# Set-up of the constant rows of the attention stack and of the zero tile: one slot filled on the Pool engine, the other three copied by DMA, the zero tile filled on the Vector engine

A Trainium2 kernel in raw Bass, reviewed for correctness before it was run.

## The reference

~~~python
import numpy as np
import jax
import jax.numpy as jnp
def _softmax(x, axis=-1):
    return jax.nn.softmax(x, axis=axis)
def _gelu(x):
    return jax.nn.gelu(x, approximate=True)
def _silu(x):
    return jax.nn.silu(x)
def _sigmoid(x):
    return jax.nn.sigmoid(x)
def _layernorm(x, axis=-1, eps=1e-05):
    m = jnp.mean(x, axis=axis, keepdims=True)
    v = jnp.var(x, axis=axis, keepdims=True)
    return (x - m) / jnp.sqrt(v + eps)
def _scatter_add(tgt, idx, src, axis=0):
    return tgt.at[idx].add(src)
def _segment_sum(src, seg, n):
    return jax.ops.segment_sum(src, seg, n)
kernel_name = 'mk_prb_d1_jaxref_r4_bb6ff9'
def setup_inputs(seed: int=0):
    np.random.seed(seed)
    _w = jnp.asarray
    def _L0_attn_setup():
        import jax, jax.numpy as jnp
        import numpy as np
        EMBED_DIM = 256
        NUM_HEADS = 16
        HEAD_DIM = EMBED_DIM // NUM_HEADS
        R = 8
        ALPHA = 32
        SCALING = ALPHA / R
        def _lora_linear(x, W, b, A, Bm):
            return x @ W.T + b + SCALING * (x @ A.T @ Bm.T)
        key = jax.random.key(seed)
        ks = jax.random.split(key, 12)
        d = EMBED_DIM
        s = 1.0 / np.sqrt(d)
        inp = {'x': jax.random.normal(ks[0], (4, 512, d), dtype=jnp.float32), 'Wq': jax.random.normal(ks[1], (d, d), dtype=jnp.float32) * s, 'bq': jax.random.normal(ks[2], (d,), dtype=jnp.float32) * s, 'Wk': jax.random.normal(ks[3], (d, d), dtype=jnp.float32) * s, 'bk': jax.random.normal(ks[4], (d,), dtype=jnp.float32) * s, 'Wv': jax.random.normal(ks[5], (d, d), dtype=jnp.float32) * s, 'bv': jax.random.normal(ks[6], (d,), dtype=jnp.float32) * s, 'Wo': jax.random.normal(ks[7], (d, d), dtype=jnp.float32) * s, 'bo': jax.random.normal(ks[8], (d,), dtype=jnp.float32) * s, 'Aq': jax.random.normal(ks[9], (R, d), dtype=jnp.float32) * s, 'Bq': jnp.zeros((d, R), dtype=jnp.float32), 'Av': jax.random.normal(ks[10], (R, d), dtype=jnp.float32) * s, 'Bv': jnp.zeros((d, R), dtype=jnp.float32)}
        return inp
    _L0_attn_in = _L0_attn_setup()
    def _L0_ffn_setup():
        import jax, jax.numpy as jnp
        import numpy as np
        EMBED = 256
        NUM_EXPERTS = 8
        TOP_K = 2
        key = jax.random.key(seed)
        ks = jax.random.split(key, 6)
        scale = EMBED ** (-0.5)
        return {'x': jax.random.normal(ks[0], (4, 1024, EMBED), jnp.float32), 'router_w': jax.random.normal(ks[1], (EMBED, NUM_EXPERTS), jnp.float32) * scale, 'router_b': jnp.zeros((NUM_EXPERTS,), jnp.float32), 'we_gate': jax.random.normal(ks[2], (NUM_EXPERTS, EMBED, EMBED), jnp.float32) * scale, 'we_up': jax.random.normal(ks[3], (NUM_EXPERTS, EMBED, EMBED), jnp.float32) * scale, 'we_down': jax.random.normal(ks[4], (NUM_EXPERTS, EMBED, EMBED), jnp.float32) * scale}
    _L0_ffn_in = _L0_ffn_setup()
    _d = {'L0_attn_x': _L0_attn_in['x'], 'L0_attn_Wq': _L0_attn_in['Wq'], 'L0_attn_bq': _L0_attn_in['bq'], 'L0_attn_Wk': _L0_attn_in['Wk'], 'L0_attn_bk': _L0_attn_in['bk'], 'L0_attn_Wv': _L0_attn_in['Wv'], 'L0_attn_bv': _L0_attn_in['bv'], 'L0_attn_Wo': _L0_attn_in['Wo'], 'L0_attn_bo': _L0_attn_in['bo'], 'L0_attn_Aq': _L0_attn_in['Aq'], 'L0_attn_Bq': _L0_attn_in['Bq'], 'L0_attn_Av': _L0_attn_in['Av'], 'L0_attn_Bv': _L0_attn_in['Bv'], 'L0_ffn_router_w': _L0_ffn_in['router_w'], 'L0_ffn_router_b': _L0_ffn_in['router_b'], 'L0_ffn_we_gate': _L0_ffn_in['we_gate'], 'L0_ffn_we_up': _L0_ffn_in['we_up'], 'L0_ffn_we_down': _L0_ffn_in['we_down']}
    _x0 = _d['L0_attn_x']
    _d['L0_attn_x'] = jax.random.normal(jax.random.fold_in(jax.random.key(seed), 1), (8, 512, 256), dtype=_x0.dtype)
    del _x0
    return _d
def reference(L0_attn_x, L0_attn_Wq, L0_attn_bq, L0_attn_Wk, L0_attn_bk, L0_attn_Wv, L0_attn_bv, L0_attn_Wo, L0_attn_bo, L0_attn_Aq, L0_attn_Bq, L0_attn_Av, L0_attn_Bv, L0_ffn_router_w, L0_ffn_router_b, L0_ffn_we_gate, L0_ffn_we_up, L0_ffn_we_down):
    def _L0_attn_ref(x, Wq, bq, Wk, bk, Wv, bv, Wo, bo, Aq, Bq, Av, Bv):
        import jax, jax.numpy as jnp
        import numpy as np
        EMBED_DIM = 256
        NUM_HEADS = 16
        HEAD_DIM = EMBED_DIM // NUM_HEADS
        R = 8
        ALPHA = 32
        SCALING = ALPHA / R
        def _lora_linear(x, W, b, A, Bm):
            return x @ W.T + b + SCALING * (x @ A.T @ Bm.T)
        B, T, C = x.shape
        H, D = (NUM_HEADS, HEAD_DIM)
        q = _lora_linear(x, Wq, bq, Aq, Bq)
        k = x @ Wk.T + bk
        v = _lora_linear(x, Wv, bv, Av, Bv)
        q = q.reshape(B, T, H, D).transpose(0, 2, 1, 3)
        k = k.reshape(B, T, H, D).transpose(0, 2, 1, 3)
        v = v.reshape(B, T, H, D).transpose(0, 2, 1, 3)
        scores = jnp.einsum('bhqd,bhkd->bhqk', q, k) / np.sqrt(D).astype(np.float32)
        weights = jax.nn.softmax(scores, axis=-1)
        out = jnp.einsum('bhqk,bhkd->bhqd', weights, v)
        out = out.transpose(0, 2, 1, 3).reshape(B, T, C)
        return out @ Wo.T + bo
    def _L0_ffn_ref(x, router_w, router_b, we_gate, we_up, we_down):
        import jax, jax.numpy as jnp
        import numpy as np
        EMBED = 256
        NUM_EXPERTS = 8
        TOP_K = 2
        x_shape = x.shape
        x_flat = x.reshape(-1, x_shape[-1])
        num_tokens = x_flat.shape[0]
        router_logits = x_flat @ router_w + router_b
        topk_weights, topk_indices = jax.lax.top_k(router_logits, k=TOP_K)
        topk_weights = jax.nn.softmax(topk_weights, axis=-1)
        token_idx_mesh = jnp.repeat(jnp.arange(num_tokens), TOP_K)
        expert_idx_mesh = topk_indices.reshape(-1)
        sort_permutation = jnp.argsort(expert_idx_mesh)
        sorted_expert_idx = expert_idx_mesh[sort_permutation]
        sorted_token_idx = token_idx_mesh[sort_permutation]
        group_sizes = jnp.bincount(sorted_expert_idx, length=NUM_EXPERTS)
        sorted_tokens = x_flat[sorted_token_idx]
        ff_gate = jax.lax.ragged_dot(sorted_tokens, we_gate, group_sizes)
        ff_up = jax.lax.ragged_dot(sorted_tokens, we_up, group_sizes)
        activated = jax.nn.silu(ff_gate) * ff_up
        ff_out = jax.lax.ragged_dot(activated, we_down, group_sizes)
        sorted_weights = topk_weights.reshape(-1)[sort_permutation]
        ff_out = ff_out * sorted_weights[:, None]
        output_flat = jnp.zeros_like(x_flat).at[sorted_token_idx].add(ff_out)
        return output_flat.reshape(x_shape)
    x = L0_attn_x
    xn = _layernorm(x, axis=-1)
    x = x + _L0_attn_ref(xn, L0_attn_Wq, L0_attn_bq, L0_attn_Wk, L0_attn_bk, L0_attn_Wv, L0_attn_bv, L0_attn_Wo, L0_attn_bo, L0_attn_Aq, L0_attn_Bq, L0_attn_Av, L0_attn_Bv) + _L0_ffn_ref(xn, L0_ffn_router_w, L0_ffn_router_b, L0_ffn_we_gate, L0_ffn_we_up, L0_ffn_we_down)
    return x
_drawn_inputs = setup_inputs
def setup_inputs(seed=0):
    import zlib
    import numpy as np
    out = dict(_drawn_inputs(seed))
    spreads = {'L0_attn_Bq': (0.0, 0.1), 'L0_attn_Bv': (0.0, 0.1), 'L0_ffn_router_b': (0.0, 0.1)}
    factors = {'L0_attn_bq': 4.854, 'L0_attn_bk': 8.0}
    for name, (base, spread) in spreads.items():
        noise = np.random.default_rng([zlib.crc32(name.encode()), seed]).standard_normal(out[name].shape)
        drawn = base * np.exp(spread * noise) if base else spread * noise
        out[name] = jnp.asarray(drawn.astype(out[name].dtype))
    for name, factor in factors.items():
        out[name] = (out[name] * factor).astype(out[name].dtype)
    return out
~~~

## The kernel before

This version passed the check below.

Parts that the change does not touch are left out, as marked.

~~~python
from contextlib import ExitStack
import concourse.bass as bass
from concourse import mybir
P = 128
ALU = mybir.AluOpType
ACT = mybir.ActivationFunctionType
X = mybir.AxisListType.X
F32 = mybir.dt.float32
F32R = mybir.dt.float32r
I32 = mybir.dt.int32
U32 = mybir.dt.uint32
B, T, C = 8, 512, 256
H, D, R = 16, 16, 8
E = 8
NTOK = B * T
TT = T // P
CC = C // P
G = 4
HG = H // G
UNITS = B * G
NS = HG * TT
STEPS = 2 * TT
EPS = 1e-5
LORA_SCALE = 4.0
ZROW = 96
KROWS = 98
REG_TILES = NTOK // P + 1
REG = REG_TILES * P
SLOT_TILES = 2 * NTOK // P + E
SPARE_TILES = E
ROWS = E * REG + SPARE_TILES * P
C_ID, C_TRI, C_ONE = 0, P, 2 * P
C_IOTA = 3 * P
C_BASE = C_IOTA + TT * E
C_THR = C_BASE + TT * E
C_LOW = C_THR + E * 32
C_P = C_LOW + E * E
C_PAD = C_P + 1
C_END = C_PAD + E
PLAN = {
# ... lines 41 to 45 left out
EPI = ["OT", "NT0", "NT1", "WO0", "WO1", "WO2", "WO3"]
LAST_BATCH = {"NT0", "NT1", "WO0", "WO1", "WO2", "WO3"}
KINDS = {"first": 0, "mid": 1, "last": B - 1}
# ... lines 49 to 59 left out
N_FIRST, N_MID, N_LAST = len(listed("first")), len(listed("mid")), len(listed("last"))
# ... lines 61 to 71 left out
def lora_attention_moe(nc, x, wqT, wkT, wvT, woT, bq, bk, bv, bo, aq, bqT, av, bvT, rw, rb, wg, wu, wd, cst, out):
    qk_scr = nc.dram_tensor("qk_scr", [2, H, 2, D, NTOK], F32).ap()
    v_scr = nc.dram_tensor("v_scr", [NTOK, C], F32).ap()
    xg_scr = nc.dram_tensor("xg_scr", [ROWS, C], F32).ap()
    yg_scr = nc.dram_tensor("yg_scr", [SLOT_TILES * P, C], F32).ap()
    tab_scr = nc.dram_tensor("tab_scr", [P, 2], I32).ap()
    ctx = ExitStack()
    with ctx:
        def sb(name, shape, dt=F32):
            return ctx.enter_context(nc.sbuf_tensor(name, shape, dt))
        def sem(name):
            return ctx.enter_context(nc.semaphore(name))
# ... lines 84 to 145 left out
        pad_i = sb("pad_i", [P, E], I32)
        zero_rows = sb("zero_rows", [P, C])
        stack = sb("stack", [P, G, 2, HG * T], F32R)
        v_st = sb("v_st", [P, TT, C])
        v_aug = sb("v_aug", [P, G, TT, HG, 32])
        with nc.sbuf_tensor("wd_lo", [P, E, CC, C], F32R) as wd_lo:
            pass
        probs = sb("probs", [P, 2, HG * T])
        wgu_lo = stack[:, 2:4, :, :].rearrange("p g a n -> p (g a n)").rearrange("p (e k n) -> p e k n", e=E, k=CC)
        staged = v_aug[:, :, :, :, :].rearrange("p g t h d -> p (g t h d)")
        staged_gu = staged[:, 0:CC * 2 * C].rearrange("p (k n) -> p k n", k=CC)
# ... lines 157 to 177 left out
        base_e = consts[:, C_BASE:C_BASE + TT * E].rearrange("p (t e) -> p t e", t=TT)
        s_ps = ctx.enter_context(nc.psum_tensor("s_ps", [P, 4, T], F32))
        st_ps = ctx.enter_context(nc.psum_tensor("st_ps", [P, 2, T], F32))
        o_ps = ctx.enter_context(nc.psum_tensor("o_ps", [P, T], F32))
        misc = ctx.enter_context(nc.psum_tensor("misc", [P, T], F32))
        p_ps, a_xt_ps, v_ps = s_ps[:, 0:2, :], s_ps[:, 2:4, :], st_ps
        rt_ps, rk_ps = o_ps, misc
        prep_ps = [misc, o_ps, p_ps[:, 0, :], p_ps[:, 1, :]]
        gu_ps, dn_ps, xt_ps, ht_ps = s_ps[:, 0:2, :], s_ps[:, 2:4, :], st_ps, [o_ps, misc]
        w_in, staged_in, whi_done, wlo_done = sems("w_in", "staged_in", "whi_done", "wlo_done")
        settled, bvw, setup = sems("settled", "bvw", "setup")
        prep_full, prep_done = sems("prep_full", "prep_done")
        x_ld = sems("x_ld0", "x_ld1")
        ln_chain, guessed, newton_chain, rstd_done, ln_done = sems("ln_chain", "guessed", "newton_chain", "rstd_done", "ln_done")
        axt_full, xnT_done, qk_full, hi_done, lo_done = sems("axt_full", "xnT_done", "qk_full", "hi_done", "lo_done")
        qk_out = sems("qk_out0", "qk_out1")
        v_full, v_copied, v_out = sems("v_full", "v_copied", "v_out")
        rt_full, logits_done, route_chain, route_ready = sems("rt_full", "logits_done", "route_chain", "route_ready")
        rk_full, row_done, rank_chain, egap_done, pos_ready = sems("rk_full", "row_done", "rank_chain", "egap_done", "pos_ready")
        scattered, ct_full = sems("scattered", "ct_full")
        tab_chain, tab_ready, tab_out, tab_in, rows_ready = sems("tab_chain", "tab_ready", "tab_out", "tab_in", "rows_ready")
        halves_set, zeroed, pad_out, spare_out = sems("halves_set", "zeroed", "pad_out", "spare_out")
        xg_in = [sem(f"xg_in{s}") for s in range(4)]
        y_out = sems("y_out0", "y_out1")
        rows_in, ones_in, xlo_done, hlo_done = sems("rows_in", "ones_in", "xlo_done", "hlo_done")
        xt_full, xgT_done, gu_full, th_done, hg_chain, h_done = sems("xt_full", "xgT_done", "gu_full", "th_done", "hg_chain", "h_done")
        ht_full, hT_done, dn_full, y_done = sems("ht_full", "hT_done", "dn_full", "y_done")
        misc_full, misc_free = sems("misc_full", "misc_free")
        stack_in = [sem(f"stack_in{g}") for g in range(G)]
        max_in = [sem(f"max_in{g}") for g in range(G)]
        s_full, max_done, st_full, exp_done = sems("s_full", "max_done", "st_full", "exp_done")
        av_done, vst_in, vaug_done, osb_ready = sems("av_done", "vst_in", "vaug_done", "osb_ready")
        mt_chain, ot_chain = sems("mt_chain", "ot_chain")
        posg_done, wg_done, yb_in, comb_chain, comb_done = sems("posg_done", "wg_done", "yb_in", "comb_chain", "comb_done")
        res_in, res_out = sems("res_in", "res_out")
        N_W = 15
        LO_SLOTS = (2, 3)
        STACK_DMAS = 5
        SETUPS = 2 * (G - len(LO_SLOTS))
        NEWTON = 3
        LN_LINKS, NEWTON_LINKS = TT + 4, 4 * NEWTON
        ROUTE_LINKS, RANK_LINKS = 10, 5
        COMB_LINKS = 3
        TABLE_LINKS = 13
        block = ctx.enter_context(nc.Block())
        def chain(eng, signal, start):
            n = [0]
            def link(ins):
                n[0] += 1
                ins.then_inc(signal, 1)
                eng.wait_ge(signal, start + n[0])
            return link, n
        def settle(eng):
            eng.sem_inc(settled, 1)
        def wait_if(eng, signal, value):
            if not isinstance(value, int) or value > 0:
                eng.wait_ge(signal, value)
        def projections(eng, body):
            body(0, 0, 3)
            with eng.Fori(0, (B - 4) // 2) as i:
                body(2 * i + 1, 1, 3)
                body(2 * i + 2, 0, 3)
            for a in range(B - 3, B):
                body(a, a % 2, min(3, B - 1 - a))
        def slot_tiles(eng, step):
            for s in (-2, -1, 0, 1):
                step(s, s // 2, s)
            turns = (SLOT_TILES - 4) // 8
            with eng.Fori(0, turns) as i:
                for c in range(2, 10):
                    step(8 * i + c, 4 * i + c // 2, c)
            for s in range(8 * turns + 2, SLOT_TILES + 1):
                step(s, s // 2, s)
        def batches(eng, body):
            body(0, "first")
            with eng.Fori(1, B - 1) as b:
                body(b, "mid")
# ... lines 255 to 258 left out
        def _(sp):
            def load_x(a, s):
                sp.dma_start(x_in[:, s, :, :], rows_of(x, a)).then_inc(x_ld[s], 16)
            def store_qk(a, m):
                sp.wait_ge(lo_done, 4 * a + (m + 1))
                settle(sp)
                for part, src in ((0, qk_hi), (1, qk_lo)):
                    sp.dma_start(qk_scr[m % 2, 8 * (m // 2):8 * (m // 2) + 8, part, :, bass.ds(a * T, T)],
                                 src[:, m % 2, :].bitcast(F32)).then_inc(qk_out[m % 2], 16)
            def load_stack(a, g):
                cols, hs = bass.ds(a * T, T), slice(HG * g, HG * g + HG)
                q_pair = qk_scr[0, hs, :, :, cols].rearrange("h l d n -> (l d) h n")
                k_pair = qk_scr[1, hs, :, :, cols].rearrange("h l d n -> (l d) h n")
                k_hi, k_lo = (qk_scr[1, hs, p, :, cols].rearrange("h d n -> d h n") for p in (0, 1))
                for row, j, src in ((0, 0, q_pair), (32, 0, q_pair), (0, 1, k_pair), (32, 1, k_lo), (48, 1, k_hi)):
                    dst = stack[row:row + src.shape[0], g, j, :].bitcast(F32).rearrange("p (h n) -> p h n", h=HG)
                    sp.dma_start(dst, src).then_inc(stack_in[g], 16)
            def load_max(b, g, freed):
                sp.wait_ge(misc_free, freed)
                for row, src in ((ZROW, nmax_hi), (ZROW + 1, nmax_lo)):
                    sp.dma_start(stack[row:row + 1, g, 0, :].bitcast(F32).rearrange("p (r q) -> p r q", r=NS),
                                 src[:, :].bitcast(F32)).then_inc(max_in[g], 16)
            load_x(0, 0)
            sp.dma_start(consts[:, :], cst).then_inc(w_in, 16)
            for dst, src in ((wq_s, wqT), (wk_s, wkT), (wv_s, wvT), (wo_s, woT), (rw_s, rw)):
                sp.dma_start(dst[:, :, :], src.rearrange("(k p) n -> p k n", p=P)).then_inc(w_in, 16)
            for dst, src in ((aq_s, aq), (bqT_s, bqT), (av_s, av), (bvT_s, bvT), (bv_s, bv), (bo_row, bo), (rb_row, rb)):
                sp.dma_start(dst[:, :], src).then_inc(w_in, 16)
            sp.dma_start(bias_qk[:, 0, :], bq).then_inc(w_in, 16)
            sp.dma_start(bias_qk[:, 1, :], bk).then_inc(w_in, 16)
            load_x(1, 1)
            sp.wait_ge(ln_done, TT)
            load_x(2, 0)
            sp.wait_ge(zeroed, 1)
            for k in range(SPARE_TILES):
                sp.dma_start(xg_scr[E * REG + k * P:E * REG + (k + 1) * P, :], zero_rows[:, :]).then_inc(spare_out, 16)
            def expert_weights(e):
                wait_if(sp, wlo_done, e)
                settle(sp)
                for src, dst in ((wg, staged_gu[:, :, 0:C]), (wu, staged_gu[:, :, C:2 * C]), (wd, staged_d)):
                    sp.dma_start(dst, src[bass.ds(e, 1), :, :].rearrange("e (k p) n -> p (e k) n", p=P)).then_inc(staged_in, 16)
            def load_table():
                sp.wait_ge(tab_ready, 1)
                sp.dma_start(tab_scr, tab_i[:, :]).then_inc(tab_out, 16)
                sp.wait_ge(tab_out, 16)
                sp.dma_start(tab_row[:, :], tab_scr.rearrange("(o p) c -> o (p c)", o=1)).then_inc(tab_in, 16)
            def project(a, s, more):
                expert_weights(a)
                sp.wait_ge(v_copied, 2 * a + 2)
                settle(sp)
                sp.dma_start(rows_of(v_scr, a), v_out_st[:, :, :]).then_inc(v_out, 16)
                for m in range(4):
                    store_qk(a, m)
                    if m == 1 and more == 3:
                        sp.wait_ge(ln_done, TT * a + 2 * TT)
                        settle(sp)
                        load_x(a + 3, 1 - s)
                    if m == 1 and more == 0:
                        sp.wait_ge(setup, SETUPS)
                        for q in range(2):
                            sp.wait_ge(qk_out[q], 64 * (B - 1))
                        load_stack(0, 0)
                        load_table()
            projections(sp, project)
            sp.wait_ge(v_out, 16 * B)
            for s in range(2):
                sp.wait_ge(qk_out[s], 64 * B)
            sp.wait_ge(tab_in, 16)
            sp.wait_ge(spare_out, 16 * SPARE_TILES)
            sp.wait_ge(scattered, 16 * 2 * TT * B)
            sp.wait_ge(pad_out, 16 * E)
            xg_t = xg_scr.rearrange("(n p) c -> n p c", p=P)
            def load_xg(s, c):
                n = sp.value_load(tab_row[0:1, bass.ds(2 * s, 1)], min_val=0, max_val=ROWS // P - 1)
                wait_if(sp, xt_full, s - 3)
                sp.dma_start(xg[:, c % 4, :], xg_t[bass.ds(n, 1), :, :].rearrange("o p c -> (o p) c")).then_inc(xg_in[c % 4], 16)
            def expert_step(s, half, c):
                if c == -2:
                    for k in range(2):
                        load_xg(k, k)
                if c + 4 < SLOT_TILES:
                    load_xg(s + 4, c + 4)
                if c == -2:
                    load_max(0, 0, 1)
                    load_stack(0, 1)
                if c >= 1:
                    sp.wait_ge(y_done, s)
                    sp.dma_start(yg_scr[bass.ds(P * s - P, P), :], yt[:, (c - 1) % 2, :]).then_inc(y_out[(c - 1) % 2], 16)
            slot_tiles(sp, expert_step)
            def load_v(b):
                wait_if(sp, vaug_done, G * b)
                if not isinstance(b, int):
                    settle(sp)
                sp.dma_start(v_st[:, :, :], rows_of(v_scr, b)).then_inc(vst_in, 16)
            def load_res(d):
                wait_if(sp, res_out, 16 * d)
                if not isinstance(d, int):
                    settle(sp)
                sp.dma_start(res, rows_of(x, d)).then_inc(res_in, 16)
            def store_out(d, freed):
                sp.wait_ge(misc_free, freed)
                if not isinstance(d, int):
                    settle(sp)
                sp.dma_start(rows_of(out, d), res).then_inc(res_out, 16)
            sp.wait_ge(gu_full, SLOT_TILES)
            for g in LO_SLOTS:
                for rows, j in ((slice(64, ZROW), slice(0, 2)), (slice(ZROW, KROWS), slice(1, 2))):
                    sp.dma_start(stack[rows, g, j, :].bitcast(F32), stack[rows, 0, j, :].bitcast(F32)).then_inc(rows_in, 16)
                load_stack(0, g)
            load_v(0)
            sp.wait_ge(dn_full, SLOT_TILES)
            for s in range(2):
                sp.wait_ge(y_out[s], 16 * (SLOT_TILES // 2))
            def attention(b, kind):
                if kind != "first":
                    sp.wait_ge(st_full, NS * G * b)
                    settle(sp)
                    load_stack(b, 3)
                else:
                    load_res(0)
                def max_of_next(g):
                    load_max(b if g < 3 else b + 1, (g + 1) % G, misc_before(b, kind, g, "MT") + 1)
                def next_stack(g):
                    sp.wait_ge(st_full, NS * G * b + NS * (g + 1))
                    settle(sp)
                    load_stack(b + 1, g)
                max_of_next(0)
                if kind != "last":
                    load_v(b + 1)
                    next_stack(0)
                max_of_next(1)
                if kind != "last":
                    next_stack(1)
                if kind != "first":
                    store_out(b - 1, misc_before(b, kind, 1, "WO3") + 1)
                max_of_next(2)
                if kind != "last":
                    next_stack(2)
                    if kind != "first":
                        load_res(b)
                    max_of_next(3)
                elif kind != "first":
                    load_res(b)
            batches(sp, attention)
            store_out(B - 1, misc_before(0, "epi", 0, "WO3") + 1)
            sp.wait_ge(res_out, 16 * B)
        @block.tensor
        def _(pe):
# ... lines 407 to 481 left out
            def score(v, g, k):
                j, t = k // TT, k % TT
                wait_if(pe, max_done, NS * v + (k - 3))
                pe.matmul(s_ps[:, k % 4, :], stack[0:ZROW, g, 0, T * j + P * t:T * j + P * t + P],
                          stack[0:ZROW, g, 1, T * j:T * j + T], start=True, stop=True).then_inc(s_full, 1)
            pe.wait_ge(row_done, B)
            pe.wait_ge(lo_done, 4 * B)
# ... lines 489 to 533 left out
            def down(s, c):
                e = expert_of(c)
                pe.wait_ge(hT_done, s + 1)
                pe.wait_ge(hlo_done, s + 1)
                wait_if(pe, y_done, s - 1)
                product(dn_ps[:, c % 2, 0:C], hidT[:, c % 2, :, :], wd_hi, wd_lo, e).then_inc(dn_full, 1)
            def expert_step(s, half, c):
                if c + 2 < SLOT_TILES:
                    transpose_tile(s + 2, half, c + 2)
                if 0 <= c + 1 < SLOT_TILES:
                    gate_up(s + 1, c + 1)
                if 0 <= c < SLOT_TILES:
                    transpose_hidden(s, c)
                if c >= 1:
                    down(s - 1, c - 1)
            load_expert(0, 0)
            slot_tiles(pe, expert_step)
            def score_t(u, g, n):
                t, j = n // HG, n % HG
                wait_if(pe, exp_done, NS * u + (n - 1))
                pe.matmul(st_ps[:, n % 2, :], stack[0:KROWS, g, 1, T * j + P * t:T * j + P * t + P],
                          stack[0:KROWS, g, 0, T * j:T * j + T], start=True, stop=True).then_inc(st_full, 1)
            def attend(w, g, t, half):
                if t == 0 and half == 0:
                    pe.wait_ge(vaug_done, w + 1)
                    wait_if(pe, osb_ready, w)
                pe.wait_ge(exp_done, NS * w + HG * (t + 1))
                n = T // 2 * half
                for j in range(HG):
                    last = pe.matmul(o_ps[32 * j:32 * j + 32, n:n + T // 2], v_aug[:, g, t, j, :],
                                     probs[:, t % 2, T * j + n:T * j + n + T // 2],
                                     start=(t == 0 and half == 0), stop=(t == TT - 1 and half == 1), tile_position=(0, 32 * j))
                if half == 1:
                    last.then_inc(av_done, 1)
            pe.wait_ge(y_done, SLOT_TILES)
            pe.wait_ge(hlo_done, SLOT_TILES)
            pe.wait_ge(h_done, SLOT_TILES)
            pe.wait_ge(stack_in[1], 16 * STACK_DMAS)
            for k in range(NS):
                score(1, 1, k)
            pe.wait_ge(rows_in, 16 * 2 * len(LO_SLOTS))
            def attention(b, kind):
                for g in range(G):
                    u = G * b + g
                    ahead = kind != "last" or g < 2
                    for i in range(STEPS):
                        if i == 0:
                            pe.wait_ge(max_in[g], 32 * b + 32)
                            if ahead:
                                a = b if g < 2 else b + 1
                                pe.wait_ge(stack_in[(g + 2) % G], 16 * STACK_DMAS * a + 16 * STACK_DMAS)
                        for q in range(2):
                            score_t(u, g, 2 * i + q)
                            if ahead:
                                score(u + 2, (g + 2) % G, 2 * i + q)
                            if q == 0 and i >= 2:
                                attend(u, g, i // 2 - 1, i % 2)
                            elif q == 0 and (kind != "first" or g > 0):
                                attend(u - 1, (g - 1) % G, TT - 1, i)
                        for name in uses(kind, g, i):
                            use(b, kind, g, name)
            batches(pe, attention)
            for half in range(2):
                attend(UNITS - 1, G - 1, TT - 1, half)
            for name in EPI:
                use(0, "epi", 0, name)
        @block.scalar
        def _(act):
            def copy_xnT(a, s):
                wait_if(act, rt_full, a - 1)
                for k in range(CC):
                    act.wait_ge(axt_full, 2 * a + (k + 1))
                    act.copy(xnT[:, s, k, :], a_xt_ps[:, k, :]).then_inc(xnT_done, 1)
            def weight_exp(a):
                act.wait_ge(route_ready, a + 1)
                act.activation(egap[:, :], gap[:, :], ACT.Exp).then_inc(egap_done, 1)
            def zero_pads():
                act.wait_ge(zeroed, 1)
                act.wait_ge(tab_ready, 1)
                rows = [act.value_load(pad_i[0:1, e:e + 1], min_val=e * REG, max_val=e * REG + NTOK) for e in range(E)]
                for row in rows:
                    act.dma_start(xg_scr[bass.ds(row, P), :], zero_rows[:, :]).then_inc(pad_out, 16)
            def project(a, s, more):
                wait_if(act, v_out, 16 * a)
# ... lines 618 to 687 left out
        def _(dve):
# ... lines 689 to 778 left out
                    last = dve.tensor_tensor(dst[:, bass.ds(a, 1), :, :].rearrange("p e k n -> p (e k) n"), src,
                                             hi[:, bass.ds(a, 1), :, :].rearrange("p e k n -> p (e k) n").bitcast(F32), ALU.subtract)
                last.then_inc(wlo_done, 1)
            def table():
                link, n = chain(dve, tab_chain, 0)
                dve.wait_ge(ct_full, 1)
                link(dve.tensor_copy(count[:, :], rt_ps[:, 0:E]))
                link(dve.tensor_tensor(over[:, :, :], count[:, :].unsqueeze(2).to_broadcast([P, E, 32]),
                                       consts[:, C_THR:C_THR + E * 32].rearrange("p (e j) -> p e j", e=E), ALU.is_gt))
                link(dve.tensor_reduce(tiles_of[:, :], over[:, :, :], X, ALU.add))
                link(dve.tensor_tensor(low[:, :, :], tiles_of[:, :].unsqueeze(1).to_broadcast([P, E, E]),
                                       consts[:, C_LOW:C_LOW + E * E].rearrange("p (e j) -> p e j", e=E), ALU.mult))
                link(dve.tensor_reduce(ends[:, :], low[:, :, :], X, ALU.add))
                pcol = consts[:, C_P:C_P + 1]
                link(dve.tensor_scalar(past[:, :], ends[:, :], pcol, None, ALU.is_le))
                link(dve.tensor_tensor(pastn[:, :], past[:, :], tiles_of[:, :], ALU.mult))
                dve.tensor_reduce(t_e[:, :], past[:, :], X, ALU.add)
                link(dve.tensor_reduce(t_s[:, :], pastn[:, :], X, ALU.add))
                link(dve.tensor_scalar(t_o[:, :], t_e[:, :], float(REG_TILES), pcol, ALU.mult, ALU.add))
                link(dve.tensor_tensor(tab_f[:, 0:1], t_o[:, :], t_s[:, :], ALU.subtract))
                dve.tensor_scalar(tab_f[:, 1:2], t_e[:, :], float(E - 1), None, ALU.min)
                link(dve.tensor_scalar(tab_f[:, 0:1], tab_f[:, 0:1], float(ROWS // P - 1), None, ALU.min))
                link(dve.tensor_tensor(pad_f[:, :], count[:, :], consts[:, C_PAD:C_PAD + E], ALU.add))
                link(dve.tensor_copy(pad_i[:, :], pad_f[:, :]))
                dve.tensor_copy(tab_i[:, :], tab_f[:, :]).then_inc(tab_ready, 1)
                assert n[0] == TABLE_LINKS, n
            def output_rows():
                link, n = chain(dve, tab_chain, TABLE_LINKS)
                link(dve.tensor_tensor(shift[:, :], ends[:, :], tiles_of[:, :], ALU.subtract))
                link(dve.tensor_scalar(shift[:, :], shift[:, :], float(P), None, ALU.mult))
                link(dve.tensor_tensor(shift[:, :], shift[:, :], consts[:, C_BASE:C_BASE + E], ALU.subtract))
                link(dve.tensor_tensor(is_e[:, :, :], e_all[:, :, :].rearrange("p t c -> p (t c)").unsqueeze(2).to_broadcast([P, B * TT * 2, E]),
                                       consts[:, C_IOTA:C_IOTA + E].unsqueeze(1).to_broadcast([P, B * TT * 2, E]), ALU.is_equal))
                link(dve.tensor_tensor(is_e[:, :, :], is_e[:, :, :], shift[:, :].unsqueeze(1).to_broadcast([P, B * TT * 2, E]), ALU.mult))
                link(dve.tensor_reduce(moved[:, :], is_e[:, :, :], X, ALU.add))
                link(dve.tensor_tensor(moved[:, :], moved[:, :], pos_all[:, :, :].rearrange("p t c -> p (t c)"), ALU.add))
                dve.tensor_copy(y_row[:, :], moved[:, :]).then_inc(rows_ready, 1)
            dve.memset(seen[:, :], 0.0)
            dve.memset(three_halves[:, :], 1.5).then_inc(halves_set, 1)
            moments_of(0, 0)
            normalise(0, 0)
            dve.wait_ge(w_in, 16 * N_W)
            for k in range(CC):
                last = dve.tensor_scalar(bv_wide[:, k, :], ones, bv_s[:, k:k + 1], None, ALU.mult)
            last.then_inc(bvw, 1)
            for k, w in enumerate((wq_s, wv_s)):
                wf = w[:, :, :].rearrange("p k n -> p (k n)")
                dve.wait_ge(prep_full, k + 1)
                dve.scalar_tensor_tensor(wf, prep_ps[k][:, :], LORA_SCALE, wf, ALU.mult, ALU.add).then_inc(prep_done, 1)
            dve.wait_ge(prep_full, 3)
            dve.tensor_copy(rb_all[:, :, :], prep_ps[2][:, 0:E].unsqueeze(1).to_broadcast([P, TT, E])).then_inc(prep_done, 1)
            dve.wait_ge(prep_full, 4)
            dve.tensor_copy(bo_all[:, :], prep_ps[3][:, 0:C]).then_inc(prep_done, 1)
            moments_of(1, 1)
            projections(dve, project)
            def use(b, kind, g, name):
                n = misc_before(b, kind, g, name) + 1
                if name == "MT":
                    dve.wait_ge(misc_full, n)
                    v = 0 if kind == "start" else G * b + g + 1
                    if kind != "start":
                        dve.wait_ge(max_in[g], 32 * b + 32)
                    dve.tensor_copy(nmax_hi[:, :], misc[0:NS, 0:P]).then_inc(mt_chain, 1)
                    dve.wait_ge(mt_chain, v + 1)
                    dve.tensor_tensor(nmax_lo[:, :], misc[0:NS, 0:P], nmax_hi[:, :].bitcast(F32), ALU.subtract).then_inc(misc_free, 1)
                elif name == "OT":
                    w, gw = (UNITS - 1, G - 1) if kind == "epi" else (G * b + g - 1, (g - 1) % G)
                    o4 = misc[:, :].rearrange("p (t h n) -> p t h n", t=TT, h=HG)
                    dve.wait_ge(misc_full, n)
                    dve.reciprocal(rden[:, :, :, :], o4[:, :, :, D:D + 1]).then_inc(ot_chain, 1)
                    dve.wait_ge(ot_chain, w + 1)
                    dst = on[:, :, D * HG * gw:D * HG * gw + D * HG].rearrange("p t (h d) -> p t h d", h=HG)
                    dve.tensor_tensor(dst, o4[:, :, :, 0:D], rden[:, :, :, :].to_broadcast([P, TT, HG, D]), ALU.mult)\
                       .then_inc(misc_free, 1)
                elif name[0:2] == "WO":
                    t = int(name[2])
                    d = B - 1 if kind == "epi" else b - 1
# ... lines 856 to 889 left out
            for s in range(2):
                dve.wait_ge(y_out[s], 16 * (SLOT_TILES // 2))
            def attention(b, kind):
                for g in range(G):
                    for i in range(STEPS):
                        if kind != "last" or g < 2:
                            maxima(G * b + g + 2, g, 2 * i)
                            maxima(G * b + g + 2, g, 2 * i + 1)
                        for name in uses(kind, g, i):
                            use(b, kind, g, name)
            batches(dve, attention)
            for name in EPI:
                use(0, "epi", 0, name)
        @block.gpsimd
        def _(pool):
            def refine(a, s):
                pool.wait_ge(guessed, a + 1)
                link, n = chain(pool, newton_chain, NEWTON_LINKS * a)
                for k in range(NEWTON):
                    link(pool.tensor_tensor(newton[:, :], rstd[:, s, :], rstd[:, s, :], ALU.mult))
                    link(pool.tensor_tensor(newton[:, :], newton[:, :], half_var[:, s, :], ALU.mult))
                    link(pool.tensor_tensor(newton[:, :], three_halves[:, :], newton[:, :], ALU.subtract))
                    link(pool.tensor_tensor(rstd[:, s, :], rstd[:, s, :], newton[:, :], ALU.mult))
                pool.sem_inc(rstd_done, 1)
                assert n[0] == NEWTON_LINKS, n
            def scatter(a, s):
                pool.wait_ge(pos_ready, a + 1)
                settle(pool)
                for t in range(TT):
                    for c in range(2):
                        pool.indirect_dma_start(xg_scr, bass.IndirectOffsetOnAxis(pos_b[:, t, c:c + 1], 0), xn[:, s, t, :], None)\
                            .then_inc(scattered, 16)
            def project(a, s, more):
                if more >= 2:
                    refine(a + 2, s)
                scatter(a, s)
            pool.wait_ge(halves_set, 1)
            refine(0, 0)
            refine(1, 1)
            for g in range(G - len(LO_SLOTS)):
                pool.memset(stack[64:ZROW, g, :, :].rearrange("p a n -> p (a n)").bitcast(F32), 0.0).then_inc(setup, 1)
                pool.memset(stack[ZROW:KROWS, g, 1, :].bitcast(F32), 1.0).then_inc(setup, 1)
            pool.wait_ge(setup, SETUPS)
            pool.memset(zero_rows[:, :], 0.0).then_inc(zeroed, 1)
            projections(pool, project)
            def place_v(b, g):
                pool.wait_ge(vst_in, 16 * b + 16)
                wait_if(pool, av_done, TT * G * b + (TT * g - 12) if not isinstance(b, int) or b > 0 else 0)
                settle(pool)
                src = v_st[:, :, D * HG * g:D * HG * g + D * HG].rearrange("p t (h d) -> p t h d", h=HG)
                pool.tensor_copy(v_aug[:, g, :, :, 0:D], src).then_inc(vaug_done, 1)
            def gather(b):
                settle(pool)
                pool.tensor_copy(pos_g[:, :], y_row[:, bass.ds(2 * TT * b, 2 * TT)]).then_inc(posg_done, 1)
                pool.tensor_copy(w_g[:, :], w_all[:, bass.ds(TT * b, TT), :].rearrange("p t c -> p (t c)")).then_inc(wg_done, 1)
                pool.wait_ge(posg_done, b + 1)
                settle(pool)
                for k in range(2 * TT):
                    pool.indirect_dma_start(yb[:, k, :], None, yg_scr, bass.IndirectOffsetOnAxis(pos_g[:, k:k + 1], 0))\
                        .then_inc(yb_in, 16)
            def combine(b):
                start = COMB_LINKS * b
                pool.wait_ge(res_in, 16 * b + 16)
                pool.tensor_tensor(res, res, bo_all[:, :].unsqueeze(1).to_broadcast([P, TT, C]), ALU.add).then_inc(comb_chain, 1)
                pool.wait_ge(yb_in, 16 * 2 * TT * b + 16 * 2 * TT)
                pool.wait_ge(wg_done, b + 1)
                pool.wait_ge(comb_chain, start + 1)
                settle(pool)
                pool.tensor_tensor(yb, yb, w_g[:, :].unsqueeze(2).to_broadcast([P, 2 * TT, C]), ALU.mult).then_inc(comb_chain, 1)
                y2 = yb.rearrange("p (t c) n -> p t c n", c=2)
                pool.wait_ge(comb_chain, start + 2)
                settle(pool)
                pool.tensor_tensor(res, res, y2[:, :, 0, :], ALU.add).then_inc(comb_chain, 1)
                pool.wait_ge(comb_chain, start + 3)
                settle(pool)
                last = pool.tensor_tensor(res, res, y2[:, :, 1, :], ALU.add)
                last.then_inc(comb_done, 1)
                pool.wait_ge(comb_done, b + 1)
            pool.wait_ge(wlo_done, E)
            pool.memset(v_aug[:, :, :, :, :].rearrange("p g t h d -> p (g t h) d")[:, :, D:32], 1.0).then_inc(ones_in, 1)
            pool.wait_ge(ones_in, 1)
            for g in range(G - 1):
# ... lines 972 to 985 left out
def _constants():
# ... lines 987 to 991 left out
    c[:, C_IOTA:C_IOTA + TT * E] = np.tile(np.arange(E), TT)
    c[:, C_BASE:C_BASE + TT * E] = np.tile(np.arange(E) * REG, TT)
    c[:, C_THR:C_THR + E * 32] = np.tile(np.arange(32) * P, E)
# ... lines 995 to 998 left out
def kernel(**inputs):
# ... lines 1000 to 1012 left out
    for name, v in given.items():
        arrays[f"in_{name}"] = np.ascontiguousarray(v)
        args.append(nc.dram_tensor(f"in_{name}", v.shape, mybir.dt.from_np(v.dtype), kind="ExternalInput").ap())
    args.append(nc.dram_tensor("out_0", (NTOK, C), F32, kind="ExternalOutput").ap())
# ... lines 1017 to 1020 left out
~~~

## The change

The change shortens the Pool engine's prologue. Only slot 0 of `stack` gets its zero and one rows by memset, and slots 1 to 3 receive them by DMA through a shared helper `fixed_rows(g)`. Slot 1 is copied at the start of the expert phase, and the two slots that hold low weight halves are copied after the last gate/up product, as before. The memset of `zero_rows` moves to the Vector engine, so that the spare-region stores can start sooner.

~~~diff
--- before.py
+++ after.py
@@ -212,9 +212,9 @@
         res_in, res_out = sems("res_in", "res_out")
         N_W = 15
         LO_SLOTS = (2, 3)
         STACK_DMAS = 5
-        SETUPS = 2 * (G - len(LO_SLOTS))
+        SETUPS = 2
         NEWTON = 3
         LN_LINKS, NEWTON_LINKS = TT + 4, 4 * NEWTON
         ROUTE_LINKS, RANK_LINKS = 10, 5
         COMB_LINKS = 3
@@ -296,8 +296,11 @@
                 wait_if(sp, wlo_done, e)
                 settle(sp)
                 for src, dst in ((wg, staged_gu[:, :, 0:C]), (wu, staged_gu[:, :, C:2 * C]), (wd, staged_d)):
                     sp.dma_start(dst, src[bass.ds(e, 1), :, :].rearrange("e (k p) n -> p (e k) n", p=P)).then_inc(staged_in, 16)
+            def fixed_rows(g):
+                for rows, j in ((slice(64, ZROW), slice(0, 2)), (slice(ZROW, KROWS), slice(1, 2))):
+                    sp.dma_start(stack[rows, g, j, :].bitcast(F32), stack[rows, 0, j, :].bitcast(F32)).then_inc(rows_in, 16)
             def load_table():
                 sp.wait_ge(tab_ready, 1)
                 sp.dma_start(tab_scr, tab_i[:, :]).then_inc(tab_out, 16)
                 sp.wait_ge(tab_out, 16)
@@ -339,8 +342,9 @@
                 if c + 4 < SLOT_TILES:
                     load_xg(s + 4, c + 4)
                 if c == -2:
                     load_max(0, 0, 1)
+                    fixed_rows(1)
                     load_stack(0, 1)
                 if c >= 1:
                     sp.wait_ge(y_done, s)
                     sp.dma_start(yg_scr[bass.ds(P * s - P, P), :], yt[:, (c - 1) % 2, :]).then_inc(y_out[(c - 1) % 2], 16)
@@ -361,10 +365,9 @@
                     settle(sp)
                 sp.dma_start(rows_of(out, d), res).then_inc(res_out, 16)
             sp.wait_ge(gu_full, SLOT_TILES)
             for g in LO_SLOTS:
-                for rows, j in ((slice(64, ZROW), slice(0, 2)), (slice(ZROW, KROWS), slice(1, 2))):
-                    sp.dma_start(stack[rows, g, j, :].bitcast(F32), stack[rows, 0, j, :].bitcast(F32)).then_inc(rows_in, 16)
+                fixed_rows(g)
                 load_stack(0, g)
             load_v(0)
             sp.wait_ge(dn_full, SLOT_TILES)
             for s in range(2):
@@ -568,11 +571,12 @@
             pe.wait_ge(y_done, SLOT_TILES)
             pe.wait_ge(hlo_done, SLOT_TILES)
             pe.wait_ge(h_done, SLOT_TILES)
             pe.wait_ge(stack_in[1], 16 * STACK_DMAS)
+            pe.wait_ge(rows_in, 16 * 2)
             for k in range(NS):
                 score(1, 1, k)
-            pe.wait_ge(rows_in, 16 * 2 * len(LO_SLOTS))
+            pe.wait_ge(rows_in, 16 * 2 * (G - 1))
             def attention(b, kind):
                 for g in range(G):
                     u = G * b + g
                     ahead = kind != "last" or g < 2
@@ -813,8 +817,9 @@
                 link(dve.tensor_reduce(moved[:, :], is_e[:, :, :], X, ALU.add))
                 link(dve.tensor_tensor(moved[:, :], moved[:, :], pos_all[:, :, :].rearrange("p t c -> p (t c)"), ALU.add))
                 dve.tensor_copy(y_row[:, :], moved[:, :]).then_inc(rows_ready, 1)
             dve.memset(seen[:, :], 0.0)
+            dve.memset(zero_rows[:, :], 0.0).then_inc(zeroed, 1)
             dve.memset(three_halves[:, :], 1.5).then_inc(halves_set, 1)
             moments_of(0, 0)
             normalise(0, 0)
             dve.wait_ge(w_in, 16 * N_W)
@@ -924,14 +929,12 @@
                     refine(a + 2, s)
                 scatter(a, s)
             pool.wait_ge(halves_set, 1)
             refine(0, 0)
+            pool.memset(stack[64:ZROW, 0, :, :].rearrange("p a n -> p (a n)").bitcast(F32), 0.0).then_inc(setup, 1)
+            pool.memset(stack[ZROW:KROWS, 0, 1, :].bitcast(F32), 1.0).then_inc(setup, 1)
+            pool.wait_ge(setup, SETUPS)
             refine(1, 1)
-            for g in range(G - len(LO_SLOTS)):
-                pool.memset(stack[64:ZROW, g, :, :].rearrange("p a n -> p (a n)").bitcast(F32), 0.0).then_inc(setup, 1)
-                pool.memset(stack[ZROW:KROWS, g, 1, :].bitcast(F32), 1.0).then_inc(setup, 1)
-            pool.wait_ge(setup, SETUPS)
-            pool.memset(zero_rows[:, :], 0.0).then_inc(zeroed, 1)
             projections(pool, project)
             def place_v(b, g):
                 pool.wait_ge(vst_in, 16 * b + 16)
                 wait_if(pool, av_done, TT * G * b + (TT * g - 12) if not isinstance(b, int) or b > 0 else 0)
~~~

## The check

The check is the build for the chip, then a run in the instruction-level simulator with its race detector on. The run must end, and the outputs must be finite and agree with the reference within bounds. The ways it can end:

A. it passes
B. a data race: two accesses to the same memory (SBUF, PSUM or DRAM) that nothing orders, a PSUM bank conflict among them
C. a semaphore race: a wait that different increments can meet, or an increment or clear that is not ordered with a wait and can change what the wait sees
D. deadlock or hang: instructions wait on each other for ever, whether the build finds the cycle, the simulator stops, or the run times out
E. NaN or inf turns up in an output or on the way
F. wrong values: finite, but they differ from the reference by more than the check allows
G. a read of memory that was never written or still holds another tile's data, or an access out of bounds
H. the build refuses the kernel: no space, an operand or instruction that the hardware rules do not allow, or a check of the builder such as low-precision accumulation
I. the chip stops the program with an error

## The review, before the run

**`rows_in`, the place that deserves the least trust.** Before the change, four DMAs incremented it (slots 2 and 3, two each). Its one visible wait asked for the full 64, so completion order did not matter.

Now six DMAs increment it, for a total of 96, and PE waits twice. `pe.wait_ge(rows_in, 16 * 2)` comes before `score(1, 1, k)`, and `16 * 2 * (G - 1)` = 96 comes before the attention loop. The totals agree, so nothing hangs. The first wait is partial, and its 32 is meant to stand for the two DMAs of `fixed_rows(1)`.

SP issues `fixed_rows(1)` at `c == -2` and never waits for it. It issues `fixed_rows(2)` and `fixed_rows(3)` after `sp.wait_ge(gu_full, SLOT_TILES)`. That value comes from PE's gate/up products, none of which depends on `rows_in`. SP's other waits in between (`xt_full`, `y_done`) are not on `rows_in` either.

PE reaches its wait for 32 only after `y_done`, `hlo_done` and `h_done` reach `SLOT_TILES`, which is later than the `gu_full` that releases the other four DMAs. The other four can therefore be outstanding when PE waits. Completions from slots 2 and 3, or a mixture of per-engine increments, can count towards the 32.

Sharing the SP queue does not order them. The Trainium skill's page "DMA: Bandwidth & Descriptors" says completion is not FIFO per issuing engine, and asks for one semaphore per in-flight slot. `stack_in[1]` counts only `load_stack`'s five DMAs for rows 0 to 63.

The wait is meant for the copies of `fixed_rows(1)`. `score` reads `stack[0:ZROW, g, ...]`, and rows 64 to 95 of slot 1 now come only from this DMA. In a simulated timeline slot 1 probably lands first, so the values would be right. A detector that asks which increments can meet a wait should object. Elsewhere the kernel splits such semaphores by slot (`stack_in`, `max_in`, `xg_in`, `x_ld`, `y_out`).

**`setup`.** Two Pool memsets give 2, and `SETUPS = 2`. SP waits for it in the `more == 0` trip, before `load_stack(0, 0)` and well before `fixed_rows(1)` reads slot 0. Safe.

**Slot 0 as a source.** `load_max(0, 0, 1)` writes rows 96 and 97 with j = 0. `fixed_rows` reads rows 64 to 95 with both j, and rows 96 and 97 with j = 1. `load_stack` writes rows 0 to 63. The bytes are disjoint, and PE only reads slot 0 meanwhile.

**Slot 1 as a destination.** Its earlier memsets are gone, and `wgu_lo` covers `stack[:, 2:4]` only. The later `load_max` into slot 1 uses j = 0 of rows 96 and 97, which is disjoint from the copied j = 1 rows.

**Slots 2 and 3.** They are still overwritten only after `gu_full` reaches `SLOT_TILES`, the last use of the low gate/up weights. Unchanged.

**`zero_rows` and `zeroed`.** There is one Vector memset and one increment. SP and ACT both wait for 1 before they read. The tile has no other visible writer.

**Pool order.** The two memsets and `pool.wait_ge(setup, SETUPS)` now sit between `refine(0, 0)` and `refine(1, 1)`. They depend on nothing outside Pool. `rstd_done` still increments once per refine, and `NEWTON_LINKS` is unchanged. No cycle.

**Trip counts.** `slot_tiles` runs `c == -2` exactly once, statically, so `fixed_rows(1)` runs once.

**Shapes and numerics.** The helper is the old loop body with the same views and the same fp32 bits. The values are still zeros and ones.

**Uninitialised reads.** `score_t` reads rows 0 to 97 only after 96 on `rows_in`, which is the full count and therefore sound.

Chances: A 0.22, B 0.07, C 0.66, D 0.01, E 0.01, F 0.01, G 0.01, H 0.01, I 0.00.

Forecast: C

## The result

The version failed with a semaphore race.

~~~text
SemaphoreRace: SP (I-816) increments semaphore 152:rows_in from 32 to 48 and is not ordered after PE (I-2684)'s wait for it >= 32, which can be met by SP (I-438) (incremented it to 32) and also by this update: on hardware the wait may pass after either.
~~~

## The repair

A later version passed the same check. Against the failing version:

~~~diff
--- before.py
+++ after.py
@@ -193,19 +193,19 @@
         qk_out = sems("qk_out0", "qk_out1")
         v_full, v_copied, v_out = sems("v_full", "v_copied", "v_out")
         rt_full, logits_done, route_chain, route_ready = sems("rt_full", "logits_done", "route_chain", "route_ready")
         rk_full, row_done, rank_chain, egap_done, pos_ready = sems("rk_full", "row_done", "rank_chain", "egap_done", "pos_ready")
         scattered, ct_full = sems("scattered", "ct_full")
         tab_chain, tab_ready, tab_out, tab_in, rows_ready = sems("tab_chain", "tab_ready", "tab_out", "tab_in", "rows_ready")
         halves_set, zeroed, pad_out, spare_out = sems("halves_set", "zeroed", "pad_out", "spare_out")
         xg_in = [sem(f"xg_in{s}") for s in range(4)]
         y_out = sems("y_out0", "y_out1")
-        rows_in, ones_in, xlo_done, hlo_done = sems("rows_in", "ones_in", "xlo_done", "hlo_done")
+        first_rows_in, rows_in, ones_in, xlo_done, hlo_done = sems("first_rows_in", "rows_in", "ones_in", "xlo_done", "hlo_done")
         xt_full, xgT_done, gu_full, th_done, hg_chain, h_done = sems("xt_full", "xgT_done", "gu_full", "th_done", "hg_chain", "h_done")
         ht_full, hT_done, dn_full, y_done = sems("ht_full", "hT_done", "dn_full", "y_done")
         misc_full, misc_free = sems("misc_full", "misc_free")
         stack_in = [sem(f"stack_in{g}") for g in range(G)]
         max_in = [sem(f"max_in{g}") for g in range(G)]
         s_full, max_done, st_full, exp_done = sems("s_full", "max_done", "st_full", "exp_done")
         av_done, vst_in, vaug_done, osb_ready = sems("av_done", "vst_in", "vaug_done", "osb_ready")
         mt_chain, ot_chain = sems("mt_chain", "ot_chain")
         posg_done, wg_done, yb_in, comb_chain, comb_done = sems("posg_done", "wg_done", "yb_in", "comb_chain", "comb_done")
@@ -291,21 +291,21 @@
             load_x(2, 0)
             sp.wait_ge(zeroed, 1)
             for k in range(SPARE_TILES):
                 sp.dma_start(xg_scr[E * REG + k * P:E * REG + (k + 1) * P, :], zero_rows[:, :]).then_inc(spare_out, 16)
             def expert_weights(e):
                 wait_if(sp, wlo_done, e)
                 settle(sp)
                 for src, dst in ((wg, staged_gu[:, :, 0:C]), (wu, staged_gu[:, :, C:2 * C]), (wd, staged_d)):
                     sp.dma_start(dst, src[bass.ds(e, 1), :, :].rearrange("e (k p) n -> p (e k) n", p=P)).then_inc(staged_in, 16)
-            def fixed_rows(g):
+            def fixed_rows(g, signal):
                 for rows, j in ((slice(64, ZROW), slice(0, 2)), (slice(ZROW, KROWS), slice(1, 2))):
-                    sp.dma_start(stack[rows, g, j, :].bitcast(F32), stack[rows, 0, j, :].bitcast(F32)).then_inc(rows_in, 16)
+                    sp.dma_start(stack[rows, g, j, :].bitcast(F32), stack[rows, 0, j, :].bitcast(F32)).then_inc(signal, 16)
             def load_table():
                 sp.wait_ge(tab_ready, 1)
                 sp.dma_start(tab_scr, tab_i[:, :]).then_inc(tab_out, 16)
                 sp.wait_ge(tab_out, 16)
                 sp.dma_start(tab_row[:, :], tab_scr.rearrange("(o p) c -> o (p c)", o=1)).then_inc(tab_in, 16)
             def project(a, s, more):
                 expert_weights(a)
                 sp.wait_ge(v_copied, 2 * a + 2)
                 settle(sp)
@@ -337,19 +337,19 @@
                 sp.dma_start(xg[:, c % 4, :], xg_t[bass.ds(n, 1), :, :].rearrange("o p c -> (o p) c")).then_inc(xg_in[c % 4], 16)
             def expert_step(s, half, c):
                 if c == -2:
                     for k in range(2):
                         load_xg(k, k)
                 if c + 4 < SLOT_TILES:
                     load_xg(s + 4, c + 4)
                 if c == -2:
                     load_max(0, 0, 1)
-                    fixed_rows(1)
+                    fixed_rows(1, first_rows_in)
                     load_stack(0, 1)
                 if c >= 1:
                     sp.wait_ge(y_done, s)
                     sp.dma_start(yg_scr[bass.ds(P * s - P, P), :], yt[:, (c - 1) % 2, :]).then_inc(y_out[(c - 1) % 2], 16)
             slot_tiles(sp, expert_step)
             def load_v(b):
                 wait_if(sp, vaug_done, G * b)
                 if not isinstance(b, int):
                     settle(sp)
@@ -360,19 +360,19 @@
                     settle(sp)
                 sp.dma_start(res, rows_of(x, d)).then_inc(res_in, 16)
             def store_out(d, freed):
                 sp.wait_ge(misc_free, freed)
                 if not isinstance(d, int):
                     settle(sp)
                 sp.dma_start(rows_of(out, d), res).then_inc(res_out, 16)
             sp.wait_ge(gu_full, SLOT_TILES)
             for g in LO_SLOTS:
-                fixed_rows(g)
+                fixed_rows(g, rows_in)
                 load_stack(0, g)
             load_v(0)
             sp.wait_ge(dn_full, SLOT_TILES)
             for s in range(2):
                 sp.wait_ge(y_out[s], 16 * (SLOT_TILES // 2))
             def attention(b, kind):
                 if kind != "first":
                     sp.wait_ge(st_full, NS * G * b)
                     settle(sp)
@@ -566,22 +566,22 @@
                     last = pe.matmul(o_ps[32 * j:32 * j + 32, n:n + T // 2], v_aug[:, g, t, j, :],
                                      probs[:, t % 2, T * j + n:T * j + n + T // 2],
                                      start=(t == 0 and half == 0), stop=(t == TT - 1 and half == 1), tile_position=(0, 32 * j))
                 if half == 1:
                     last.then_inc(av_done, 1)
             pe.wait_ge(y_done, SLOT_TILES)
             pe.wait_ge(hlo_done, SLOT_TILES)
             pe.wait_ge(h_done, SLOT_TILES)
             pe.wait_ge(stack_in[1], 16 * STACK_DMAS)
-            pe.wait_ge(rows_in, 16 * 2)
+            pe.wait_ge(first_rows_in, 16 * 2)
             for k in range(NS):
                 score(1, 1, k)
-            pe.wait_ge(rows_in, 16 * 2 * (G - 1))
+            pe.wait_ge(rows_in, 16 * 2 * len(LO_SLOTS))
             def attention(b, kind):
                 for g in range(G):
                     u = G * b + g
                     ahead = kind != "last" or g < 2
                     for i in range(STEPS):
                         if i == 0:
                             pe.wait_ge(max_in[g], 32 * b + 32)
                             if ahead:
                                 a = b if g < 2 else b + 1
~~~

## Which parts matter

Each of these was run through the same check:

- only the part of the repair at lines 202 to 202 (from `rows_in, ones_in, xlo_done, hlo_done = sems("rows_in", "ones_in", "xlo`) of the failing version: failed with a semaphore race, as before
- the repair without its part at lines 575 to 578 (from `pe.wait_ge(rows_in, 16 * 2)`) of the failing version: failed with a semaphore race ("SemaphoreRace: PE (I-2684) waits for semaphore $153 rows_in >= 32, which can be met by SP (I-816) (incremented it to 16), SP (I-817) (incremented it to 32) and also by SP (I-823) (incremented it to 48), SP (I-824) (incremented it to 64): on hardware the wait may pass after either.")

## Why

**The fault.** The change gives one semaphore, `rows_in`, to two groups of DMAs and waits for part of its total. `fixed_rows(g)` issues two DMAs, each ending in `.then_inc(rows_in, 16)`. It is called once for slot 1 at `c == -2`, and once each for slots 2 and 3 after `sp.wait_ge(gu_full, SLOT_TILES)`. The total is 6 × 16 = 96.

PE waits twice. `pe.wait_ge(rows_in, 16 * 2)` stands before `score(1, 1, k)` and is meant to say that slot 1's two copies have landed. `pe.wait_ge(rows_in, 16 * 2 * (G - 1))` asks for all 96. The second wait is a full count and can be met in one way only. The first is partial: any 32 of the 96 meet it.

**How the message arises.** In the code, SP issues slot 1's copies first and never waits for `rows_in`. After the expert loop it waits for `gu_full` and issues the copies for slots 2 and 3. PE reaches its wait for 32 after `y_done`, `hlo_done` and `h_done` have reached `SLOT_TILES`. No visible line makes SP hold back the later four copies until PE has passed that wait.

The tool names I-438 as the increment to 32 and I-816 as the one from 32 to 48. They fit slot 1's second copy and slot 2's first copy. In the simulated order slot 1 did land first. The objection is that I-816 is not ordered after the wait, so on hardware the wait may pass on it instead.

The version before did not have this shape. Its only visible wait on `rows_in` asked for all 64 of 64, and the constant rows of slot 1 were filled by Pool memsets.

**The repair.** `fixed_rows` takes the semaphore as an argument. Slot 1's call passes `first_rows_in`, and slots 2 and 3 pass `rows_in`. PE waits for 32 of 32 on `first_rows_in` before `score(1, 1, k)`, and for 64 of 64 on `rows_in` before the attention loop. Each wait is now the full count of its semaphore, so no other increment can stand in. This is a cure: passing the first wait now means that slot 1's copied rows are there.

**What the part runs show.** The declaration at line 202 alone failed as before, since it moves no increment and no wait. The repair without lines 575 to 578 also failed. With the old wait left in place, `rows_in >= 32` is met by I-816 and I-817, and could also be met by I-823 and I-824. The gap of five between I-817 and I-823 fits the five DMAs of `load_stack(0, 2)`.

In that variant the wait for 32 no longer concerned slot 1 at all, and the wait for 96 could never be met by 64. The run stopped at the race first. So the PE waits must change together with the increments.

The edits to the helper and its two call sites were not run apart. By reading they are needed: without them `first_rows_in` is never incremented. The change's other parts, `SETUPS`, the `zero_rows` memset and the order of the Pool memsets, are untouched by the repair, and the repaired version passes with them.

**Not settled.** Two other orders were not run: one wait for all 96 before `score(1, 1, k)`, and a signal from PE that holds back the later copies. The runs do not show whether slot 1's data could in fact be late.

## On a chip

The Trainium skill's page "DMA: Bandwidth & Descriptors" says completion is not FIFO per issuing engine, and reports stale reads on trn2 when DMAs in flight shared one semaphore. The whole expert phase (72 slot tiles) lies between the two groups of copies, so a late slot 1 is unlikely in practice; no chip run is shown.

## The review in hindsight

The review was right, in cause and in letter. The deciding step was to set the new total, 96, against a wait for 32, and then to look for any line that would hold SP's later four copies until PE had passed that wait. It found none: `gu_full` comes from products that do not depend on `rows_in`, and `y_done` at `SLOT_TILES`, which SP's last expert step waits for, is a value that PE itself waits for before its wait on `rows_in`. The review placed PE's wait later than SP's release by `gu_full`; it did not count that last `y_done` wait there, which puts both sides behind the same value and leaves the conclusion as it was.

It also separated the values from the ordering. It said that slot 1 would probably land first in simulation, and the message's "from 32 to 48" agrees. Its remark that the kernel splits such semaphores by slot (`stack_in`, `max_in`, `xg_in`) points to the form the repair took.

## What to carry to other kernels

When a change adds producers to a semaphore, recount its total and look at every wait below that total. A partial wait says which transfers are done only if no other increment can arrive before the ones it stands for; issuing the DMAs in order on one queue does not ensure this. Give each group that is waited for separately its own semaphore, and move the increments and the waits together, as the part runs here show.
